# A change to a kernel

A Trainium2 kernel in raw Bass for eight cores. Each change is traced through the code before it is run; then its result is given, and at the end why.

## The inputs

The reference program's inputs, by name, type and shape, before any split over the cores:

~~~text
dense_ctx: float32 [1024, 16]
ids: int32 [1024, 39]
tbl_0: float32 [12500, 16]
tbl_1: float32 [125000, 16]
tbl_2: float32 [1250, 16]
tbl_3: float32 [1250, 16]
tbl_4: float32 [12500, 16]
tbl_5: float32 [1000, 16]
tbl_6: float32 [1250, 16]
tbl_7: float32 [12500, 16]
tbl_8: float32 [12500, 16]
tbl_9: float32 [125000, 16]
tbl_10: float32 [1250, 16]
tbl_11: float32 [12500, 16]
tbl_12: float32 [12500, 16]
tbl_13: float32 [125000, 16]
tbl_14: float32 [12500, 16]
tbl_15: float32 [1250, 16]
tbl_16: float32 [1250, 16]
tbl_17: float32 [1250, 16]
tbl_18: float32 [1000, 16]
tbl_19: float32 [1250, 16]
tbl_20: float32 [12500, 16]
tbl_21: float32 [12500, 16]
tbl_22: float32 [125000, 16]
tbl_23: float32 [125000, 16]
tbl_24: float32 [125000, 16]
tbl_25: float32 [1250, 16]
tbl_26: float32 [125000, 16]
tbl_27: float32 [125000, 16]
tbl_28: float32 [125000, 16]
tbl_29: float32 [1250, 16]
tbl_30: float32 [1250, 16]
tbl_31: float32 [1000, 16]
tbl_32: float32 [1250, 16]
tbl_33: float32 [125000, 16]
tbl_34: float32 [12500, 16]
tbl_35: float32 [1000, 16]
tbl_36: float32 [1250, 16]
tbl_37: float32 [12500, 16]
tbl_38: float32 [125000, 16]
W_top1: float32 [272, 512]
b_top1: float32 [512]
W_top2: float32 [512, 256]
b_top2: float32 [256]
W_top3: float32 [256, 1]
L0_rec_W0: float32 [1521, 128]
L0_rec_W1: float32 [4992, 128]
~~~

## The kernel

This version passes the check below. Parts that the changes do not touch are left out, as marked.

~~~python
import concourse.bass as bass
from concourse import mybir
from contextlib import ExitStack
import itertools
CORES = 8
BATCH, FIELDS, DIM, CIN = 1024 // CORES, 39, 16, 128
DENSE, HID1, HID2 = 16, 512, 256
P = 128
COLS = 512
CHUNK_B = COLS // DIM
CHUNKS = BATCH // CHUNK_B
BLOCKS = COLS // P
BLOCK_B = P // DIM
GW = FIELDS + 1
SPLIT = 3
NEAR_J = 10
NEAR_P = 125
NEAR_W = NEAR_J * DIM + 1
NEAR = 17
NEAR_PER_BANK = COLS // NEAR_W
# ... lines 21 to 23 left out
SPREAD_BANK = 3
NEAR_RUNS = [(0, 1, 3), (1, 1, 3), (2, 1, 3), (3, 2, 3), (5, 1, 2)]
SUMMED_BANKS = (1, 2)
EARLY = 27
LATE = FIELDS - EARLY
EARLY_ROWS = SPLIT * EARLY
ALL_ROWS = SPLIT * FIELDS
REPS = 6
# ... lines 32 to 53 stand in the diff
    points = list(itertools.product(range(3), repeat=3))
    at = {x: i for i, x in enumerate(points)}
    directions = [v for v in points if any(v) and next(c for c in v if c) == 1]
    quads, squared = [], set()
    for k, v in enumerate(directions):
        seen = set()
        for x in points:
            if x in seen:
# ... lines 62 to 65 left out
            quads.append((a, b, c, EARLY + k if k < LATE else a))
            if k >= LATE:
                squared.add(a)
    rest = [i for i in range(EARLY) if i not in squared]
    quads += [(a, a, b, b) for a, b in zip(rest[::2], rest[1::2])]
    quads += [(0, 0, 0, 0)] * (P - len(quads))
    pairs = [(a, b) for a in range(EARLY, FIELDS) for b in range(a, FIELDS)]
    pairs += [(EARLY, EARLY)] * (P - len(pairs))
# ... lines 74 to 88 stand in the diff
    M1, M2 = HID1 // P, HID2 // P
    ctx = ExitStack()
    with ctx:
        def sb(name, shape, dt=fp32):
            return ctx.enter_context(nc.sbuf_tensor(name, shape, dt))
        def sem(name):
            return ctx.enter_context(nc.semaphore(name))
        ids_sb = sb("ids_sb", [P, FIELDS], i32)
# ... lines 97 to 104 left out
        item = sb("item", [P, NEAR])
        item_mask = sb("item_mask", [P, NEAR, NEAR_J])
        emb = sb("emb", [P, FIELDS, DIM])
        parts = sb("parts", [P, DIM, ALL_ROWS], bf16)
        early_t = sb("early_t", [EARLY_ROWS, BATCH, DIM], bf16)
        all_t = sb("all_t", [ALL_ROWS, BATCH, DIM], bf16)
        kept = sb("kept", [P, CHUNKS, FIRST, COLS])
        masked = kept[:, 0:CHUNKS // 2, :, :].rearrange("p c r n -> p (c r n)")[:, 0:NEAR_BANKS * NEAR_PER_BANK * NEAR_J * DIM]\
# ... lines 113 to 125 stand in the diff
        gram = sb("gram", [P, GW, BATCH])
        room = gram[:, :, :].rearrange("p m b -> p (m b)")
        near_sb = room[:, 0:NEAR * NEAR_W].rearrange("p (t w) -> p t w", w=NEAR_W)
        distance = room[:, NEAR * NEAR_W:NEAR * (NEAR_W + BATCH)].rearrange("p (t b) -> p t b", b=BATCH)
        z2 = sb("z2", [P, BATCH])
        h1 = sb("h1", [P, M1, BATCH])
        h2 = sb("h2", [P, M2, BATCH])
        y_sb = sb("y_sb", [1, BATCH])
        sel_f = sb("sel_f", [ALL_ROWS, REPS * P + FIELDS])
        sel = sb("sel_b", [ALL_ROWS, REPS * P + FIELDS], bf16)
        id_f = sb("id_f", [P, P])
        id_b = sb("id_b", [P, P], bf16)
        mask = sb("mask", [P, BLOCK_B])
# ... lines 139 to 146 stand in the diff
        dense_sb = sb("dense_sb", [DENSE, BATCH])
        b1_sb = sb("b1_sb", [P, M1])
        wt2_sb = sb("wt2_sb", [P, M1, HID2])
# ... lines 150 to 168 stand in the diff
        def parts_ps(g):
            return banks[:, 6 + g, :].bitcast(bf16).rearrange("p (d b) -> p d b", b=P)
        ids_wide = banks[:, SPREAD_BANK:, :].rearrange("p k n -> p (k n)")[:, 0:NEAR * BATCH]\
            .rearrange("p (t b) -> p t b", b=BATCH)
        SUMMED = slice(SUMMED_BANKS[0] * NEAR_PER_BANK, (SUMMED_BANKS[-1] + 1) * NEAR_PER_BANK)
# ... lines 174 to 179 stand in the diff
        def h2_ps(m):
            return banks[:, (3, 6)[m], 0:BATCH]
        y_ps = banks[0:1, 7, 0:BATCH]
        ids_loaded = sem("ids_loaded")
        near_ids_loaded, near_sel_ready = sem("near_ids_loaded"), sem("near_sel_ready")
        near_ids_rounded, near_ids_split = sem("near_ids_rounded"), sem("near_ids_split")
        ids_spread = sem("ids_spread")
        near_loaded = [sem(f"near_loaded{i}") for i in range(len(NEAR_PIECES))]
        numbers_loaded, table_loaded = sem("numbers_loaded"), sem("table_loaded")
# ... lines 189 to 195 stand in the diff
        item_ready, item_mask_ready = sem("item_ready"), sem("item_mask_ready")
        masked_ready, near_done = sem("masked_ready"), sem("near_done")
        near_pe_summed = sem("near_pe_summed")
# ... lines 199 to 214 stand in the diff
        h1_summed, h2_summed = sem("h1_summed"), sem("h2_summed")
        h1_act, h1_dve, h2_act, h2_dve = sem("h1_act"), sem("h1_dve"), sem("h2_act"), sem("h2_dve")
        y_summed, y_ready = sem("y_summed"), sem("y_ready")
        def chunk_cols(parts_t, rows, c):
            return parts_t[0:rows, c * CHUNK_B:(c + 1) * CHUNK_B, :].rearrange("p b d -> p (b d)")
        def split_view(g):
            f0, f1, base, width = GROUPS[g]
            at = f0 if f0 < EARLY else f0 - EARLY
# ... lines 223 to 251 stand in the diff
            sp.dma_start(ids_sb[:, :], a["ids"]).then_inc(ids_loaded, 16)
            sp.dma_start(near_ids[:, :], a["near_ids"]).then_inc(near_ids_loaded, 16)
            sp.dma_start(numbers_sb[:, :], a["numbers"]).then_inc(numbers_loaded, 16)
            for i, (f0, f1) in enumerate(NEAR_PIECES):
                sp.dma_start(near_sb[:, f0:f1, :], a["near"][:, f0:f1, :]).then_inc(near_loaded[i], 16)
            sp.dma_start(id_f[:, :], a["ident"]).then_inc(id_loaded, 16)
            sp.dma_start(sel_f[:, :], a["sel"]).then_inc(sel_loaded, 16)
            sp.dma_start(w0a[:, :, :], a["w0a"]).then_inc(w0_loaded, 16)
# ... lines 260 to 266 stand in the diff
            sp.dma_start(dense_sb[:, :], a["dense_t"]).then_inc(top_loaded, 16)
            sp.dma_start(wt2_sb[:, :, :], a["wt2"].rearrange("(k p) n -> p k n", p=P)).then_inc(top_loaded, 16)
            sp.dma_start(b1_sb[:, :], a["b1"]).then_inc(top_loaded, 16)
            sp.dma_start(b2_sb[:, :], a["b2"]).then_inc(top_loaded, 16)
            sp.dma_start(wt3_sb[:, :], a["wt3"]).then_inc(top_loaded, 16)
            sp.wait_ge(y_ready, 1)
            sp.dma_start(out.rearrange("b a -> a b"), y_sb[:, :]).then_inc(y_stored, 16)
            sp.wait_ge(y_stored, 16)
        @block.gpsimd
        def _(pool):
            pool.wait_ge(ids_loaded, 16)
# ... lines 278 to 294 stand in the diff
                                        mask[:, None, :, None].broadcast_to([P, BLOCKS, BLOCK_B, FIELDS]),
                                        ALU.mult).then_inc(diag_ready, 1)
# ... lines 297 to 315 stand in the diff
                dst = e if step == 0 else part[2]
                nc.vector.tensor_tensor(dst, e, part[step], ALU.subtract).then_inc(rest_split, 1)
            def parts_copy(turn, piece, rows, dst):
                dve.wait_ge(parts_turned, 2 * turn + 2)
# ... lines 320 to 331 stand in the diff
                nc.vector.tensor_scalar(one_hot[:, f0:f1, :], distance[:, f0:f1, :], NEAR_J / 2, None,
                                        ALU.is_lt).then_inc(one_hot_ready, 1)
            def near_item(n):
                bank0, count, k = NEAR_RUNS[n]
                f0, f1 = bank0 * NEAR_PER_BANK, bank0 * NEAR_PER_BANK + count * k
                first_rows = banks[:, bank0:bank0 + count, 0:k * NEAR_W].rearrange(
                    "p a (t w) -> p a t w", w=NEAR_W)[:, :, :, NEAR_W - 1]
                dve.wait_ge(near_picked, bank0 + count)
                nc.vector.tensor_tensor(item[:, f0:f1].rearrange("p (a t) -> p a t", t=k),
                                        ids_near[:, f0:f1].rearrange("p (a t) -> p a t", t=k), first_rows,
                                        ALU.subtract).then_inc(item_ready, 1)
# ... lines 343 to 350 left out
            def near_mask(n, bank):
                k, b0 = NEAR_RUNS[n][2], bank * NEAR_PER_BANK
                rows = near_ps(bank, k)[:, :, 0:NEAR_J * DIM].rearrange("p t (j d) -> p t j d", d=DIM)
                dve.wait_ge(item_mask_ready, n + 1)
                nc.vector.tensor_tensor(masked[:, bank, 0:k, :, :], rows,
                                        item_mask[:, b0:b0 + k, :, None].broadcast_to([P, k, NEAR_J, DIM]),
                                        ALU.mult).then_inc(masked_ready, 1)
            def near_sum(n, bank):
                k, b0 = NEAR_RUNS[n][2], bank * NEAR_PER_BANK
                dve.wait_ge(masked_ready, bank + 1)
                nc.vector.tensor_reduce(emb[:, b0:b0 + k, :],
                                        masked[:, bank, 0:k, :, :].rearrange("p t j d -> p t d j"),
                                        AXIS.X, ALU.add).then_inc(near_done, 1)
# ... lines 364 to 371 left out
            nc.vector.tensor_tensor(near_ids_parts[32:64, :], near_ids[32:64, :], near_ids_hi[32:64, :],
                                    ALU.subtract).then_inc(near_ids_split, 1)
# ... lines 374 to 398 left out
            rest(0, 0)
            near_sum(4, 5)
            dve.wait_ge(early_gathered, 16 * (EARLY - NEAR))
            rest(1, 0)
            rest(0, 1)
            rest(2, 0)
            rest(3, 0)
            rest(1, 1)
# ... lines 407 to 452 stand in the diff
            dve.wait_ge(h2_summed, 2)
            nc.vector.tensor_scalar(h2[:, 1, :], h2_ps(1), b2_sb[:, 1:2], 0.0, ALU.add, ALU.max).then_inc(h2_dve, 1)
# ... lines 455 to 474 stand in the diff
                    act.wait_ge(rest_split, SPLIT_STEPS.index((g, 0)) + 1)
                nc.scalar.copy(part[step], e).then_inc(rounded, 1)
            def parts_copy(turn, piece, rows, dst):
                act.wait_ge(parts_turned, 2 * turn + 1)
# ... lines 479 to 490 stand in the diff
                nc.scalar.copy(emb_t[:, c0:c1, :, :], emb_t_ps(i)).then_inc(emb_t_copied, 1)
            def gram_copy(c, q):
                act.wait_ge(gram_ready, c * BLOCKS + q + 1)
                b0 = c * CHUNK_B + q * BLOCK_B
                nc.scalar.copy(gram[:, :, b0:b0 + BLOCK_B],
                               block_ps(c, q).rearrange("p (b m) -> p m b", m=GW)).then_inc(gram_copied, 1)
            act.wait_ge(warm_ready, 1)
            nc.scalar.activation(table_load[:, :], warm[0:1, 0:1], ACT.Abs).then_inc(table_loaded, 1)
            act.wait_ge(numbers_loaded, 16)
            for i, (f0, f1) in enumerate(NEAR_PIECES):
# ... lines 501 to 504 left out
            nc.scalar.copy(sel[:, :], sel_f[:, :]).then_inc(sel_ready, 1)
            act.wait_ge(id_loaded, 16)
            nc.scalar.copy(id_b[:, :], id_f[:, :]).then_inc(id_ready, 1)
            act.wait_ge(near_pe_summed, 1)
            nc.scalar.copy(emb[:, SUMMED, :], near_sum_ps).then_inc(near_copied, 1)
            act.wait_ge(near_copied, 1)
            act.wait_ge(near_done, 1)
            round_parts(0, 0)
            act.wait_ge(early_gathered, 16 * (EARLY - NEAR))
            round_parts(1, 0)
            round_parts(0, 1)
            act.wait_ge(near_done, 3)
            round_parts(2, 0)
            act.wait_ge(near_done, NEAR_BANKS - len(SUMMED_BANKS))
            round_parts(3, 0)
            round_parts(1, 1)
# ... lines 521 to 583 stand in the diff
                act.wait_ge(h1_summed, m + 1)
                nc.scalar.activation(h1[:, m, :], h1_ps(m), ACT.Relu, bias=b1_sb[:, m:m + 1]).then_inc(h1_act, 1)
            act.wait_ge(h2_summed, 1)
            nc.scalar.activation(h2[:, 0, :], h2_ps(0), ACT.Relu, bias=b2_sb[:, 0:1]).then_inc(h2_act, 1)
            act.wait_ge(y_summed, 1)
            nc.scalar.copy(y_sb[:, :], y_ps).then_inc(y_ready, 1)
        @block.tensor
        def _(pe):
            def turn_parts(turn, rows):
                for g in range(2):
# ... lines 594 to 634 stand in the diff
                    for q in range(BLOCKS):
                        mm = nc.tensor.matmul(emb_t_ps(i)[:, c - c0, q, :],
                                              chunk_cols(all_t, ALL_ROWS, c)[:, q * P:(q + 1) * P],
# ... lines 638 to 654 stand in the diff
                nc.tensor.matmul(h1_ps(m), wt1_d[:, m * P:(m + 1) * P], dense_sb[:, :], start=True, stop=False)
            def keep_warm(bank, count):
                for _ in range(count):
                    nc.tensor.matmul(banks[:, bank, :], warm[:, 0:P], warm[:, :], start=True, stop=True)
            pe.wait_ge(warm_ready, 1)
            keep_warm(0, WARM_START)
            pe.wait_ge(near_ids_split, 2)
            pe.wait_ge(near_sel_ready, 1)
# ... lines 663 to 665 left out
            keep_warm(0, WARM_SPREAD)
            for i, (f0, f1) in enumerate(NEAR_PIECES):
                pe.wait_ge(near_loaded[i], 16)
                pe.wait_ge(one_hot_ready, i + 1)
                for f in range(f0, f1):
                    bank, t = divmod(f, NEAR_PER_BANK)
                    mm = nc.tensor.matmul(banks[:, bank, t * NEAR_W:(t + 1) * NEAR_W], one_hot[:, f, :], near_sb[:, f, :],
                                          start=True, stop=True)
                    if f + 1 == NEAR or (f + 1) % NEAR_PER_BANK == 0:
                        mm.then_inc(near_picked, 1)
            pe.wait_ge(id_loaded, 16)
            pe.wait_ge(masked_ready, SUMMED_BANKS[-1] + 1)
            for j in range(NEAR_J):
# ... lines 679 to 692 stand in the diff
            replicate(0, 1)
            replicate(0, 2)
# ... lines 695 to 772 stand in the diff
                mm = nc.tensor.matmul(z2_ps, w1_sb[:, m, :], gram[:, m, :], start=(m == 0), stop=(m == FIELDS - 1))
            mm.then_inc(z2_ready, 1)
            for m in range(M1):
                nc.tensor.matmul(h1_ps(m), wt1_z[:, 0, m * P:(m + 1) * P], gram[:, FIELDS, :], start=False, stop=False)
            pe.wait_ge(z2_copied, 1)
            for m in range(M1):
                nc.tensor.matmul(h1_ps(m), wt1_z[:, 1, m * P:(m + 1) * P], z2[:, :],
                                 start=False, stop=True).then_inc(h1_summed, 1)
            for m in range(M2):
                for j in range(M1):
                    if m == 0:
                        pe.wait_ge(h1_dve if j % 2 else h1_act, j // 2 + 1)
                    mm = nc.tensor.matmul(h2_ps(m), wt2_sb[:, j, m * P:(m + 1) * P], h1[:, j, :],
                                          start=(j == 0), stop=(j == M1 - 1))
                mm.then_inc(h2_summed, 1)
            for j in range(M2):
                pe.wait_ge(h2_dve if j else h2_act, 1)
                mm = nc.tensor.matmul(y_ps, wt3_sb[:, j:j + 1], h2[:, j, :], start=(j == 0), stop=(j == M2 - 1))
            mm.then_inc(y_summed, 1)
def pair_rows(np, rows):
    none = FIELDS * FIELDS
    return_ab, return_ba = np.full((P, TILES), none), np.full((P, TILES), none)
    seen = set()
    for t, (r, s) in enumerate(PRODUCTS):
        for i in range(P):
            f, g = rows[r][i], rows[s][i]
            if (min(f, g), max(f, g)) in seen:
                continue
            seen.add((min(f, g), max(f, g)))
            return_ab[i, t] = f * FIELDS + g
            if f != g:
                return_ba[i, t] = g * FIELDS + f
    assert len(seen) == FIELDS * (FIELDS + 1) // 2
    return return_ab, return_ba
def kernel(**inputs):
# ... lines 808 to 811 left out
    sizes = [inputs[f"tbl_{f}"].shape[0] for f in range(FIELDS)]
    near_fields = [f for f in range(FIELDS) if sizes[f] <= NEAR_P * NEAR_J]
    order = near_fields + [f for f in range(FIELDS) if f not in near_fields]
# ... lines 815 to 817 left out
    for t, f in enumerate(near_fields):
# ... lines 819 to 825 left out
    rows = field_rows()
    sel = np.zeros((ALL_ROWS, REPS * P + FIELDS), np.float32)
    for part in range(SPLIT):
        for r in range(REPS):
            for i in range(P):
                sel[part_row(rows[r][i], part), r * P + i] = 1.0
        for f in range(FIELDS):
            sel[part_row(f, part), REPS * P + f] = 1.0
    block_mask = np.zeros((P, BLOCK_B), np.float32)
    for b in range(BLOCK_B):
        block_mask[b * DIM:(b + 1) * DIM, b] = 1.0
    w0 = inputs["L0_rec_W0"].reshape(FIELDS, FIELDS, CIN)[order][:, order].reshape(FIELDS * FIELDS, CIN)
    w0 = np.concatenate([w0, np.zeros((1, CIN), np.float32)])
    ab, ba = pair_rows(np, rows)
    w1 = inputs["L0_rec_W1"].reshape(FIELDS, CIN, CIN)[order]
    shared = {
# ... lines 842 to 845 left out
        "sel": sel, "ident": np.eye(P, dtype=np.float32), "block_mask": block_mask,
        "w0a": w0[ab], "w0b": w0[ba],
# ... lines 848 to 855 left out
    for core in range(CORES):
# ... lines 857 to 868 left out
~~~

## The check

Each version is built for the chip and then run in the instruction-level simulator with its race detector on. The run must end, and the outputs must be finite and agree with the reference within bounds. A version can fail by a data race, a semaphore race, a deadlock, NaN or inf, wrong values, a read of memory that it has not written, or a refusal by the build. The simulator fills memory that was never written with NaN and refuses most reads of bytes that still belong to an earlier tile.

## Change 1, to the kernel above

~~~diff
--- before.py
+++ after.py
@@ -32,22 +32,24 @@
 PRODUCTS = [(0, 1), (0, 2), (1, 2), (0, 3), (1, 3), (2, 3), (4, 5)]
 FIRST, SECOND = 3, 4
 TILES = FIRST + SECOND
-PIECES = [(c, 0, BLOCKS) for c in range(CHUNKS - 1)] + [(CHUNKS - 1, 0, BLOCKS // 2), (CHUNKS - 1, BLOCKS // 2, BLOCKS)]
 EARLY_TILES = [(c, t) for c in range(CHUNKS) for t in range(FIRST)]
 LATE_TILES = [(c, t) for c in range(CHUNKS) for t in range(FIRST, TILES)]
-TILE_ORDER = [(0, 0), (0, 1), (0, 2), (1, 0), (1, 1), (2, 0), (1, 2), (2, 1), (3, 0), (2, 2), (3, 2), (3, 1)] + LATE_TILES
-LATE_WHOLE = [(0, 5), (0, 6), (1, 6)]
-HALVED = [(2, 1), (2, 2), (3, 1), (3, 2)] + [x for x in LATE_TILES if x not in LATE_WHOLE]
-POOL_EARLY = [(2, 1), (3, 1), (3, 2)]
-POOL_PRODUCTS = POOL_EARLY + [(0, 3), (0, 6), (1, 6), (2, 6), (3, 4), (3, 6)]
-DVE_PRODUCTS = [(0, 0), (0, 1), (0, 2), (1, 0), (1, 1), (1, 2), (2, 0), (2, 2), (3, 0)] + \
-    [x for x in LATE_TILES if x not in POOL_PRODUCTS]
-WHOLE = [x for x in TILE_ORDER if x not in HALVED]
-WHOLE_SLOTS, HI_SLOTS, RAW_SLOTS = 4, 5, 7
-WARM_START, WARM_SPREAD, WARM_NEAR, WARM_TURNED = 7, 1, 14, 3
+TILE_ORDER = EARLY_TILES + LATE_TILES
+PROD_SLOTS = 16
+REP_BANK = {(0, 0): 4, (0, 1): 5, (0, 2): 3, (1, 0): 2, (1, 1): 4, (1, 2): 5, (2, 0): 6, (2, 1): 7,
+            (2, 2): 4, (3, 0): 5, (3, 1): 6, (3, 2): 7,
+            (0, 3): 4, (0, 4): 5, (0, 5): 5, (1, 3): 6, (1, 4): 5, (1, 5): 5,
+            (2, 3): 4, (2, 4): 5, (2, 5): 5, (3, 3): 6, (3, 4): 5, (3, 5): 5}
+KEPT_ORDER = [(c, r) for c in range(CHUNKS) for r in range(FIRST)] + [(c, 4) for c in range(CHUNKS)]
+REP_ORDER = [(0, 0), (0, 1), (0, 2), (1, 0), (1, 1), (1, 2), (2, 0), (2, 1), (2, 2), (3, 0), (3, 1), (3, 2)] + \
+    [(c, r) for c in range(CHUNKS) for r in range(FIRST, REPS)]
+GRAM_BANK = [[7, 0, 7, 0], [7, 1, 0, 7], [7, 2, 1, 0], [7, 3, 4, 6]]
+WARM_START, WARM_SPREAD, WARM_NEAR, WARM_TURNED = 7, 1, 7, 3
+LATE_A = 35
 GROUPS = [(0, 9, 0, EARLY), (NEAR, EARLY, 0, EARLY), (9, 15, 0, EARLY), (15, NEAR, 0, EARLY),
-          (EARLY, FIELDS, EARLY_ROWS, LATE)]
-SPLIT_STEPS = [(0, 0), (1, 0), (0, 1), (2, 0), (3, 0), (1, 1), (2, 1), (3, 1), (4, 0), (4, 1)]
+          (EARLY, LATE_A, EARLY_ROWS, LATE), (LATE_A, FIELDS, EARLY_ROWS, LATE)]
+SPLIT_STEPS = [(0, 0), (1, 0), (0, 1), (2, 0), (3, 0), (1, 1), (2, 1), (3, 1), (4, 0), (4, 1), (5, 0), (5, 1)]
+EARLY_STEPS = 8
 def part_row(field, part):
     return part * EARLY + field if field < EARLY else EARLY_ROWS + part * LATE + field - EARLY
 def field_rows():
@@ -74,15 +76,10 @@
     return [[q[r] for q in quads] for r in range(4)] + [[p[r] for p in pairs] for r in range(2)]
 def tile_done(c, t):
     return TILE_ORDER.index((c, t)) + 1
-def rep_number(c, r):
-    return c * FIRST + r if r < FIRST else (CHUNKS + c) * FIRST + r - FIRST
-REP_ORDER = sorted(((c, r) for c in range(CHUNKS) for r in range(REPS)), key=lambda x: rep_number(*x))
-DVE_KEPT = [(0, 1)]
-ACT_KEPT = [x for x in REP_ORDER if x not in DVE_KEPT]
-def product_done(c, t):
-    return (POOL_PRODUCTS if (c, t) in POOL_PRODUCTS else DVE_PRODUCTS).index((c, t)) + 1
-def halved_tile_done(h):
-    return tile_done(*HALVED[h])
+def rep_done(c, r):
+    return REP_ORDER.index((c, r)) + 1
+def gram_done(c, q):
+    return c * BLOCKS + q + 1
 def build(nc, a, tables, out):
     fp32, fp32r, bf16, i32 = mybir.dt.float32, mybir.dt.float32r, mybir.dt.bfloat16, mybir.dt.int32
     ALU, ACT, AXIS = mybir.AluOpType, mybir.ActivationFunctionType, mybir.AxisListType
@@ -113,13 +110,9 @@
             .rearrange("p (k t j d) -> p k t j d", t=NEAR_PER_BANK, j=NEAR_J, d=DIM)
         one_hot = kept[:, CHUNKS // 2:, :, :].rearrange("p c r n -> p (c r n)")[:, 0:NEAR * BATCH]\
             .rearrange("p (t b) -> p t b", b=BATCH)
-        kept_late = sb("kept_late", [P, 2, FIRST, COLS])
-        whole = sb("whole", [P, WHOLE_SLOTS, COLS])
-        raw = sb("raw", [P, RAW_SLOTS, COLS])
-        hi = sb("hi", [P, HI_SLOTS, COLS], fp32r)
-        lo = sb("lo", [P, HI_SLOTS, COLS], fp32r)
-        x1 = sb("x1", [P, 2, COLS])
-        x1_t = sb("x1_t", [P, 2, BLOCKS, CIN])
+        kept_late = sb("kept_late", [P, CHUNKS, COLS])
+        prod = sb("prod", [P, PROD_SLOTS, COLS])
+        x1_t = sb("x1_t", [P, CHUNKS, BLOCKS, CIN])
         emb_t = sb("emb_t", [P, CHUNKS, BLOCKS, FIELDS])
         emb_diag = sb("emb_diag", [P, CHUNKS, BLOCKS, BLOCK_B, GW])
         warm = sb("warm", [P, COLS], bf16)
@@ -139,8 +132,6 @@
         w0a = sb("w0a_sb", [P, TILES, CIN])
         w0b = sb("w0b_sb", [P, TILES, CIN])
         w0 = sb("w0", [P, TILES, CIN])
-        w0_hi = sb("w0_hi", [P, TILES, CIN], fp32r)
-        w0_lo = sb("w0_lo", [P, TILES, CIN], fp32r)
         w1_sb = sb("w1_sb", [P, FIELDS, CIN])
         wt1_z = sb("wt1_z", [P, 2, HID1])
         wt1_d = sb("wt1_d", [DENSE, HID1])
@@ -150,19 +141,16 @@
         b2_sb = sb("b2_sb", [P, M2])
         wt3_sb = sb("wt3_sb", [P, M2])
         banks = ctx.enter_context(nc.psum_tensor("banks", [P, 8, COLS], fp32))
-        def x1_ps(c):
-            return banks[:, c, :]
-        def rep_ps(n):
-            return banks[:, 4 + n % 2, :]
-        def x1_t_ps(i):
-            _, q0, q1 = PIECES[i]
-            return banks[:, 6 if i < CHUNKS else 4, 0:(q1 - q0) * CIN].rearrange("p (q o) -> p q o", o=CIN)
+        def x1_t_ps(c, q):
+            return banks[:, c, q * CIN:(q + 1) * CIN]
+        def rep_ps(c, r):
+            return banks[:, REP_BANK[c, r], :]
         EMB_T_CHUNKS = [(0, 3), (3, 4)]
         def emb_t_ps(i):
             c0, c1 = EMB_T_CHUNKS[i]
             return banks[:, 6 + i, 0:(c1 - c0) * BLOCKS * FIELDS].rearrange("p (c q m) -> p c q m", q=BLOCKS, m=FIELDS)
         def block_ps(c, q):
-            return banks[:, c if q % 2 else 7, 0:BLOCK_B * GW]
+            return banks[:, GRAM_BANK[c][q], 0:BLOCK_B * GW]
         HALF_D = DIM // 2
         COPIED = [[slice(0, CHUNK_B), slice(CHUNK_B, 2 * CHUNK_B), slice(2 * CHUNK_B, BATCH)],
                   [slice(0, CHUNK_B), slice(CHUNK_B, BATCH)]]
@@ -174,6 +162,9 @@
         near_sum_ps = banks[:, 6, 0:len(SUMMED_BANKS) * NEAR_PER_BANK * DIM].rearrange("p (t d) -> p t d", d=DIM)
         def near_ps(bank, k):
             return banks[:, bank, 0:k * NEAR_W].rearrange("p (t w) -> p t w", w=NEAR_W)
+        w0b_ps = [banks[:, 0, 0:COLS], banks[:, 1, 0:TILES * CIN - COLS]]
+        w0_flat, w0a_flat, w0b_flat = (x[:, :, :].rearrange("p t o -> p (t o)") for x in (w0, w0a, w0b))
+        W0_PIECES = [(0, COLS), (COLS, TILES * CIN)]
         z2_ps = banks[:, 4, 0:BATCH]
         def h1_ps(m):
             return banks[:, (0, 1, 2, 5)[m], 0:BATCH]
@@ -189,7 +180,8 @@
         sel_loaded, id_loaded, mask_loaded = sem("sel_loaded"), sem("id_loaded"), sem("mask_loaded")
         w0_loaded, w1_loaded, top_loaded = sem("w0_loaded"), sem("w1_loaded"), sem("top_loaded")
         y_stored = sem("y_stored")
-        early_gathered, late_gathered = sem("early_gathered"), sem("late_gathered")
+        early_gathered = sem("early_gathered")
+        late_gathered = [sem(f"late_gathered{i}") for i in range(2)]
         ids_near_ready, warm_ready = sem("ids_near_ready"), sem("warm_ready")
         distance_ready, one_hot_ready = sem("distance_ready"), sem("one_hot_ready")
         near_picked = sem("near_picked")
@@ -199,16 +191,13 @@
         near_copied = sem("near_copied")
         rounded, rest_split = sem("rounded"), sem("rest_split")
         sel_ready, id_ready, diag_ones = sem("sel_ready"), sem("id_ready"), sem("diag_ones")
-        w0_summed, w0_hi_ready, w0_lo_ready = sem("w0_summed"), sem("w0_hi_ready"), sem("w0_lo_ready")
+        w0b_passed, w0_summed = sem("w0b_passed"), sem("w0_summed")
         parts_turned = sem("parts_turned")
         parts_t_ready = [sem(f"parts_t_ready{i}") for i in range(2)]
         parts_t_act_ready = [sem(f"parts_t_act_ready{i}") for i in range(2)]
         rep_ready = sem("rep_ready")
-        kept_ready, kept_dve_ready = sem("kept_ready"), sem("kept_dve_ready")
-        prod_ready, pool_prod_ready = sem("prod_ready"), sem("pool_prod_ready")
-        hi_ready, lo_ready = sem("hi_ready"), sem("lo_ready")
-        tile_added = sem("tile_added")
-        x1_copied, x1_turned, x1_t_copied = sem("x1_copied"), sem("x1_turned"), sem("x1_t_copied")
+        kept_ready, prod_ready = sem("kept_ready"), sem("prod_ready")
+        tile_added, x1_t_copied = sem("tile_added"), sem("x1_t_copied")
         emb_turned, emb_t_copied, diag_ready = sem("emb_turned"), sem("emb_t_copied"), sem("diag_ready")
         gram_ready, gram_copied = sem("gram_ready"), sem("gram_copied")
         z2_ready, z2_copied = sem("z2_ready"), sem("z2_copied")
@@ -223,29 +212,13 @@
             part = [parts[:, :, base + s * width + at:base + s * width + at + f1 - f0] for s in range(SPLIT)]
             return emb[:, f0:f1, :].rearrange("p f d -> p d f"), part
         def kept_rep(c, r):
-            return kept[:, c, r, :] if r < FIRST else kept_late[:, c % 2, r - FIRST, :]
+            return kept[:, c, r, :] if r < FIRST else kept_late[:, c, :]
+        def prod_of(c, t):
+            return prod[:, TILE_ORDER.index((c, t)) % PROD_SLOTS, :]
         def wait_kept(engine, c, r):
-            if (c, r) in DVE_KEPT:
-                engine.wait_ge(kept_dve_ready, DVE_KEPT.index((c, r)) + 1)
-            else:
-                engine.wait_ge(kept_ready, ACT_KEPT.index((c, r)) + 1)
-        def product(engine, ops, c, t, done):
-            r, s = PRODUCTS[t]
-            wait_kept(engine, c, r)
-            wait_kept(engine, c, s)
-            if (c, t) in WHOLE:
-                n = WHOLE.index((c, t))
-                if n >= WHOLE_SLOTS:
-                    engine.wait_ge(tile_added, tile_done(*WHOLE[n - WHOLE_SLOTS]))
-                dst = whole[:, n % WHOLE_SLOTS, :]
-            else:
-                h = HALVED.index((c, t))
-                if h >= RAW_SLOTS:
-                    engine.wait_ge(lo_ready, h - RAW_SLOTS + 1)
-                dst = raw[:, h % RAW_SLOTS, :]
-            ops.tensor_tensor(dst, kept_rep(c, r), kept_rep(c, s), ALU.mult).then_inc(done, 1)
+            engine.wait_ge(kept_ready, KEPT_ORDER.index((c, r)) + 1)
         def wait_product(engine, c, t):
-            engine.wait_ge(pool_prod_ready if (c, t) in POOL_PRODUCTS else prod_ready, product_done(c, t))
+            engine.wait_ge(prod_ready, tile_done(c, t))
         block = ctx.enter_context(nc.Block())
         @block.sync
         def _(sp):
@@ -260,7 +233,8 @@
             sp.dma_start(w0b[:, :, :], a["w0b"]).then_inc(w0_loaded, 16)
             sp.dma_start(mask[:, :], a["block_mask"]).then_inc(mask_loaded, 16)
             sp.wait_ge(early_gathered, 16 * (EARLY - NEAR))
-            sp.wait_ge(late_gathered, 16 * LATE)
+            sp.wait_ge(late_gathered[0], 16 * (LATE_A - EARLY))
+            sp.wait_ge(late_gathered[1], 16 * (FIELDS - LATE_A))
             sp.dma_start(w1_sb[:, :, :], a["w1"]).then_inc(w1_loaded, 16)
             sp.dma_start(wt1_z[:, :, :], a["wt1"][0:2 * P, :].rearrange("(k p) n -> p k n", p=P)).then_inc(top_loaded, 16)
             sp.dma_start(wt1_d[:, :], a["wt1"][2 * P:2 * P + DENSE, :]).then_inc(top_loaded, 16)
@@ -278,17 +252,12 @@
             for f in range(NEAR, FIELDS):
                 pool.indirect_dma_start(emb[:, f, :], None, tables[f - NEAR],
                                         bass.IndirectOffsetOnAxis(ap=ids_sb[:, f:f + 1], axis=0)
-                                        ).then_inc(early_gathered if f < EARLY else late_gathered, 16)
+                                        ).then_inc(early_gathered if f < EARLY else late_gathered[0 if f < LATE_A else 1], 16)
             pool.wait_ge(mask_loaded, 16)
             for c in range(CHUNKS):
                 nc.gpsimd.tensor_copy(emb_diag[:, c, :, :, FIELDS],
                                       mask[:, None, :].broadcast_to([P, BLOCKS, BLOCK_B])).then_inc(diag_ones, 1)
-            for c, t in POOL_EARLY:
-                product(pool, nc.gpsimd, c, t, pool_prod_ready)
             for c in range(CHUNKS):
-                for t in range(FIRST, TILES):
-                    if (c, t) in POOL_PRODUCTS:
-                        product(pool, nc.gpsimd, c, t, pool_prod_ready)
                 pool.wait_ge(emb_t_copied, 1 if c < EMB_T_CHUNKS[0][1] else 2)
                 nc.gpsimd.tensor_tensor(emb_diag[:, c, :, :, 0:FIELDS],
                                         emb_t[:, c, :, None, :].broadcast_to([P, BLOCKS, BLOCK_B, FIELDS]),
@@ -297,19 +266,16 @@
         @block.vector
         def _(dve):
             def multiply(c, t):
-                if (c, t) in DVE_PRODUCTS:
-                    product(dve, nc.vector, c, t, prod_ready)
-            def keep(c, r):
-                n = rep_number(c, r)
-                dve.wait_ge(rep_ready, n + 1)
-                nc.vector.tensor_copy(kept_rep(c, r), rep_ps(n)).then_inc(kept_dve_ready, 1)
-            def low_part(c, t):
-                if (c, t) in WHOLE:
-                    return
-                h = HALVED.index((c, t))
-                dve.wait_ge(hi_ready, h + 1)
-                nc.vector.tensor_tensor(lo[:, h % HI_SLOTS, :], raw[:, h % RAW_SLOTS, :],
-                                        hi[:, h % HI_SLOTS, :].bitcast(fp32), ALU.subtract).then_inc(lo_ready, 1)
+                r, s = PRODUCTS[t]
+                n = TILE_ORDER.index((c, t))
+                wait_kept(dve, c, r)
+                if (c, s) in KEPT_ORDER:
+                    wait_kept(dve, c, s)
+                else:
+                    dve.wait_ge(rep_ready, rep_done(c, s))
+                if n >= PROD_SLOTS:
+                    dve.wait_ge(tile_added, n - PROD_SLOTS + 1)
+                nc.vector.tensor_tensor(prod_of(c, t), kept_rep(c, r), rep_ps(c, s), ALU.mult).then_inc(prod_ready, 1)
             def rest(g, step):
                 e, part = split_view(g)
                 dve.wait_ge(rounded, SPLIT_STEPS.index((g, step)) + 1)
@@ -320,12 +286,6 @@
                 b = COPIED[turn][piece]
                 nc.vector.tensor_copy(dst[:, b, HALF_D:DIM],
                                       parts_ps(1)[0:rows, :, b].rearrange("p d b -> p b d")).then_inc(parts_t_ready[turn], 1)
-            def x1_t_copy(i):
-                c, q0, q1 = PIECES[i]
-                dve.wait_ge(x1_turned, i + 1)
-                if c >= 2:
-                    dve.wait_ge(gram_ready, (c - 1) * BLOCKS)
-                nc.vector.tensor_copy(x1_t[:, c % 2, q0:q1, :], x1_t_ps(i)).then_inc(x1_t_copied, 1)
             def near_hot(i):
                 f0, f1 = NEAR_PIECES[i]
                 dve.wait_ge(distance_ready, i + 1)
@@ -407,46 +367,32 @@
             rest(2, 1)
             rest(3, 1)
             dve.wait_ge(w0_loaded, 32)
-            nc.vector.tensor_tensor(w0[:, :, :], w0a[:, :, :], w0b[:, :, :], ALU.add).then_inc(w0_summed, 1)
+            for i, (k0, k1) in enumerate(W0_PIECES):
+                dve.wait_ge(w0b_passed, i + 1)
+                nc.vector.tensor_tensor(w0_flat[:, k0:k1], w0a_flat[:, k0:k1], w0b_ps[i], ALU.add).then_inc(w0_summed, 1)
             parts_copy(0, 0, EARLY_ROWS, early_t)
-            keep(0, 1)
             parts_copy(0, 1, EARLY_ROWS, early_t)
             multiply(0, 0)
             parts_copy(0, 2, EARLY_ROWS, early_t)
             multiply(0, 1)
             multiply(0, 2)
-            multiply(1, 0)
-            multiply(1, 1)
-            multiply(1, 2)
-            dve.wait_ge(w0_hi_ready, 1)
-            nc.vector.tensor_tensor(w0_lo[:, :, :], w0[:, :, :], w0_hi[:, :, :].bitcast(fp32),
-                                    ALU.subtract).then_inc(w0_lo_ready, 1)
-            multiply(2, 0)
-            multiply(2, 2)
-            dve.wait_ge(late_gathered, 16 * LATE)
+            for c in range(1, CHUNKS - 1):
+                for t in range(FIRST):
+                    multiply(c, t)
+            dve.wait_ge(late_gathered[0], 16 * (LATE_A - EARLY))
             rest(4, 0)
+            multiply(3, 0)
             rest(4, 1)
-            multiply(3, 0)
-            low_part(2, 1)
+            multiply(3, 1)
+            multiply(3, 2)
+            dve.wait_ge(late_gathered[1], 16 * (FIELDS - LATE_A))
+            rest(5, 0)
+            rest(5, 1)
             parts_copy(1, 0, ALL_ROWS, all_t)
             parts_copy(1, 1, ALL_ROWS, all_t)
-            low_part(2, 2)
-            low_part(3, 1)
-            low_part(3, 2)
             for c in range(CHUNKS):
-                if c:
-                    low_part(c - 1, 6)
-                multiply(c, 3)
-                if c >= 2:
-                    x1_t_copy(c - 2)
-                multiply(c, 4)
-                multiply(c, 5)
-                low_part(c, 3)
-                low_part(c, 4)
-                low_part(c, 5)
-            low_part(CHUNKS - 1, 6)
-            for i in range(CHUNKS - 2, len(PIECES)):
-                x1_t_copy(i)
+                for t in range(FIRST, TILES):
+                    multiply(c, t)
             for m in range(1, M1, 2):
                 dve.wait_ge(h1_summed, m + 1)
                 nc.vector.tensor_scalar(h1[:, m, :], h1_ps(m), b1_sb[:, m:m + 1], 0.0, ALU.add, ALU.max).then_inc(h1_dve, 1)
@@ -455,20 +401,8 @@
         @block.scalar
         def _(act):
             def keep(c, r):
-                n = rep_number(c, r)
-                act.wait_ge(rep_ready, n + 1)
-                if r >= FIRST and c >= 2:
-                    for products in POOL_PRODUCTS, DVE_PRODUCTS:
-                        wait_product(act, *[x for x in products if x[0] == c - 2 and x[1] >= FIRST][-1])
-                nc.scalar.copy(kept_rep(c, r), rep_ps(n)).then_inc(kept_ready, 1)
-            def high_part(c, t):
-                if (c, t) in WHOLE:
-                    return
-                h = HALVED.index((c, t))
-                wait_product(act, c, t)
-                if h >= HI_SLOTS:
-                    act.wait_ge(tile_added, halved_tile_done(h - HI_SLOTS))
-                nc.scalar.copy(hi[:, h % HI_SLOTS, :], raw[:, h % RAW_SLOTS, :]).then_inc(hi_ready, 1)
+                act.wait_ge(rep_ready, rep_done(c, r))
+                nc.scalar.copy(kept_rep(c, r), rep_ps(c, r)).then_inc(kept_ready, 1)
             def round_parts(g, step):
                 e, part = split_view(g)
                 if step:
@@ -479,12 +413,9 @@
                 b = COPIED[turn][piece]
                 nc.scalar.copy(dst[:, b, 0:HALF_D],
                                parts_ps(0)[0:rows, :, b].rearrange("p d b -> p b d")).then_inc(parts_t_act_ready[turn], 1)
-            def x1_copy(i):
-                c, q0, q1 = PIECES[i]
+            def x1_t_copy(c):
                 act.wait_ge(tile_added, tile_done(c, TILES - 1))
-                if c >= 2:
-                    act.wait_ge(x1_turned, c - 1)
-                nc.scalar.copy(x1[:, c % 2, q0 * P:q1 * P], x1_ps(c)[:, q0 * P:q1 * P]).then_inc(x1_copied, 1)
+                nc.scalar.copy(x1_t[:, c, :, :].rearrange("p q o -> p (q o)"), banks[:, c, :]).then_inc(x1_t_copied, 1)
             def emb_t_copy(i):
                 c0, c1 = EMB_T_CHUNKS[i]
                 act.wait_ge(emb_turned, i + 1)
@@ -521,63 +452,43 @@
             round_parts(2, 1)
             round_parts(3, 1)
             parts_copy(0, 0, EARLY_ROWS, early_t)
-            act.wait_ge(w0_summed, 1)
-            nc.scalar.copy(w0_hi[:, :, :], w0[:, :, :]).then_inc(w0_hi_ready, 1)
             keep(0, 0)
+            keep(0, 1)
             parts_copy(0, 1, EARLY_ROWS, early_t)
+            keep(0, 2)
             parts_copy(0, 2, EARLY_ROWS, early_t)
-            keep(0, 2)
-            keep(1, 0)
-            keep(1, 1)
-            keep(1, 2)
-            keep(2, 0)
-            keep(2, 1)
-            keep(2, 2)
+            for c in range(1, CHUNKS - 1):
+                for r in range(FIRST):
+                    keep(c, r)
+            act.wait_ge(late_gathered[0], 16 * (LATE_A - EARLY))
+            round_parts(4, 0)
             keep(3, 0)
-            act.wait_ge(late_gathered, 16 * LATE)
-            round_parts(4, 0)
             keep(3, 1)
             round_parts(4, 1)
             keep(3, 2)
-            high_part(2, 1)
-            high_part(2, 2)
+            act.wait_ge(late_gathered[1], 16 * (FIELDS - LATE_A))
+            round_parts(5, 0)
+            round_parts(5, 1)
             parts_copy(1, 0, ALL_ROWS, all_t)
             parts_copy(1, 1, ALL_ROWS, all_t)
-            high_part(3, 1)
-            keep(0, 3)
-            high_part(3, 2)
             keep(0, 4)
             emb_t_copy(0)
             emb_t_copy(1)
-            high_part(0, 3)
-            keep(0, 5)
-            high_part(0, 4)
-            high_part(0, 5)
-            high_part(0, 6)
-            for c in range(CHUNKS - 1):
-                keep(c + 1, 3)
-                keep(c + 1, 4)
-                high_part(c + 1, 3)
-                keep(c + 1, 5)
-                high_part(c + 1, 4)
-                if c:
-                    gram_copy(c - 1, 0)
-                high_part(c + 1, 5)
-                if c:
-                    gram_copy(c - 1, 1)
-                x1_copy(c)
-                high_part(c + 1, 6)
-                if c:
-                    gram_copy(c - 1, 2)
-                    gram_copy(c - 1, 3)
-            gram_copy(CHUNKS - 2, 0)
-            gram_copy(CHUNKS - 2, 1)
-            x1_copy(CHUNKS - 1)
-            x1_copy(CHUNKS)
-            gram_copy(CHUNKS - 2, 2)
-            gram_copy(CHUNKS - 2, 3)
+            keep(1, 4)
+            x1_t_copy(0)
+            keep(2, 4)
             for q in range(BLOCKS):
-                gram_copy(CHUNKS - 1, q)
+                gram_copy(0, q)
+            x1_t_copy(1)
+            keep(3, 4)
+            for q in range(BLOCKS):
+                gram_copy(1, q)
+            x1_t_copy(2)
+            x1_t_copy(3)
+            for q in range(BLOCKS):
+                gram_copy(2, q)
+            for q in range(BLOCKS):
+                gram_copy(3, q)
             act.wait_ge(z2_ready, 1)
             nc.scalar.copy(z2[:, :], z2_ps).then_inc(z2_copied, 1)
             for m in range(0, M1, 2):
@@ -594,41 +505,26 @@
                     for d in range(HALF_D):
                         mm = nc.tensor.transpose(parts_ps(g)[0:rows, d, :], parts[:, g * HALF_D + d, 0:rows], id_b[:, :])
                     mm.then_inc(parts_turned, 1)
+            def rep_consumed(c, r):
+                if (c, r) in KEPT_ORDER:
+                    wait_kept(pe, c, r)
+                last = [t for t in range(TILES) if PRODUCTS[t][1] == r]
+                if last:
+                    wait_product(pe, c, last[-1])
             def replicate(c, r):
-                n = rep_number(c, r)
-                if n >= 2:
-                    wait_kept(pe, *REP_ORDER[n - 2])
+                earlier = [x for x in REP_ORDER[:REP_ORDER.index((c, r))] if REP_BANK[x] == REP_BANK[c, r]]
+                if earlier:
+                    rep_consumed(*earlier[-1])
                 src, rows = (early_t, EARLY_ROWS) if r < FIRST else (all_t, ALL_ROWS)
-                nc.tensor.matmul(rep_ps(n), sel[0:rows, r * P:(r + 1) * P], chunk_cols(src, rows, c),
+                nc.tensor.matmul(rep_ps(c, r), sel[0:rows, r * P:(r + 1) * P], chunk_cols(src, rows, c),
                                  start=True, stop=True).then_inc(rep_ready, 1)
             def add_tile(c, t):
-                start, stop = t == 0, t == TILES - 1
-                if (c, t) in WHOLE:
-                    pe.wait_ge(w0_summed, 1)
-                    wait_product(pe, c, t)
-                    mm = nc.tensor.matmul(x1_ps(c), w0[:, t, :], whole[:, WHOLE.index((c, t)) % WHOLE_SLOTS, :],
-                                          start=start, stop=stop)
-                else:
-                    h = HALVED.index((c, t))
-                    pe.wait_ge(w0_lo_ready, 1)
-                    pe.wait_ge(hi_ready, h + 1)
-                    nc.tensor.matmul(x1_ps(c), w0_lo[:, t, :], hi[:, h % HI_SLOTS, :], start=start, stop=False)
-                    nc.tensor.matmul(x1_ps(c), w0_hi[:, t, :], hi[:, h % HI_SLOTS, :], start=False, stop=False)
-                    pe.wait_ge(lo_ready, h + 1)
-                    mm = nc.tensor.matmul(x1_ps(c), w0_hi[:, t, :], lo[:, h % HI_SLOTS, :], start=False, stop=stop)
+                pe.wait_ge(w0_summed, len(W0_PIECES))
+                wait_product(pe, c, t)
+                for q in range(BLOCKS):
+                    mm = nc.tensor.matmul(x1_t_ps(c, q), prod_of(c, t)[:, q * P:(q + 1) * P], w0[:, t, :],
+                                          start=(t == 0 and q == 0), stop=(t == TILES - 1 and q == BLOCKS - 1))
                 mm.then_inc(tile_added, 1)
-            def turn_x1(i):
-                c, q0, q1 = PIECES[i]
-                pe.wait_ge(x1_copied, i + 1)
-                if i == 0:
-                    pe.wait_ge(emb_t_copied, 1)
-                elif i < CHUNKS:
-                    pe.wait_ge(x1_t_copied, i)
-                else:
-                    wait_kept(pe, CHUNKS - 1, REPS - 2)
-                for q in range(q0, q1):
-                    mm = nc.tensor.transpose(x1_t_ps(i)[:, q - q0, :], x1[:, c % 2, q * P:(q + 1) * P], id_f[:, :])
-                mm.then_inc(x1_turned, 1)
             def turn_emb(i):
                 c0, c1 = EMB_T_CHUNKS[i]
                 for c in range(c0, c1):
@@ -638,17 +534,17 @@
                                               sel[:, REPS * P:REPS * P + FIELDS], start=True, stop=True)
                 mm.then_inc(emb_turned, 1)
             def gram_block(c, q):
-                for i, (piece_c, q0, _) in enumerate(PIECES):
-                    if (piece_c, q0) == (c, q):
-                        pe.wait_ge(x1_t_copied, i + 1)
+                pe.wait_ge(x1_t_copied, c + 1)
                 pe.wait_ge(diag_ready, c + 1)
-                if q == 0 and c == 0:
+                before = [(k, b) for k in range(CHUNKS) for b in range(BLOCKS)
+                          if (k, b) < (c, q) and GRAM_BANK[k][b] == GRAM_BANK[c][q]]
+                if before:
+                    pe.wait_ge(gram_copied, gram_done(*before[-1]))
+                elif GRAM_BANK[c][q] == 7:
                     pe.wait_ge(emb_t_copied, 2)
-                elif q == 0:
-                    pe.wait_ge(gram_copied, c * BLOCKS - 1)
-                elif q >= 2:
-                    pe.wait_ge(gram_copied, c * BLOCKS + q - 1)
-                nc.tensor.matmul(block_ps(c, q), x1_t[:, c % 2, q, :],
+                elif GRAM_BANK[c][q] >= 4:
+                    wait_product(pe, CHUNKS - 1, TILES - 1)
+                nc.tensor.matmul(block_ps(c, q), x1_t[:, c, q, :],
                                  emb_diag[:, c, q, :, :].rearrange("p b m -> p (b m)"),
                                  start=True, stop=True).then_inc(gram_ready, 1)
             def dense_part(m):
@@ -679,14 +575,15 @@
                 mm = nc.tensor.matmul(near_sum_ps, id_f[:, :], masked[:, SUMMED_BANKS[0]:SUMMED_BANKS[-1] + 1, :, j, :]
                                       .rearrange("p k t d -> p (k t) d"), start=(j == 0), stop=(j == NEAR_J - 1))
             mm.then_inc(near_pe_summed, 1)
+            pe.wait_ge(w0_loaded, 32)
+            for i, (k0, k1) in enumerate(W0_PIECES):
+                nc.tensor.matmul(w0b_ps[i], id_f[:, :], w0b_flat[:, k0:k1], start=True, stop=True).then_inc(w0b_passed, 1)
             keep_warm(7, WARM_NEAR)
             pe.wait_ge(id_ready, 1)
-            pe.wait_ge(rest_split, len(SPLIT_STEPS) - 2)
+            pe.wait_ge(rest_split, EARLY_STEPS)
             turn_parts(0, EARLY_ROWS)
             pe.wait_ge(sel_ready, 1)
-            keep_warm(0, WARM_TURNED)
-            pe.wait_ge(parts_t_ready[0], 1)
-            pe.wait_ge(parts_t_act_ready[0], 1)
+            keep_warm(2, WARM_TURNED)
             pe.wait_ge(parts_t_ready[0], 1)
             pe.wait_ge(parts_t_act_ready[0], 1)
             replicate(0, 0)
@@ -695,78 +592,60 @@
             pe.wait_ge(parts_t_ready[0], 2)
             pe.wait_ge(parts_t_act_ready[0], 2)
             replicate(1, 0)
+            replicate(1, 1)
             add_tile(0, 0)
-            replicate(1, 1)
             replicate(1, 2)
             add_tile(0, 1)
             pe.wait_ge(parts_t_ready[0], 3)
             pe.wait_ge(parts_t_act_ready[0], 3)
             replicate(2, 0)
+            replicate(2, 1)
             add_tile(0, 2)
-            replicate(2, 1)
             add_tile(1, 0)
             replicate(2, 2)
+            add_tile(1, 1)
+            add_tile(1, 2)
             replicate(3, 0)
-            add_tile(1, 1)
             replicate(3, 1)
+            add_tile(2, 0)
             replicate(3, 2)
-            add_tile(2, 0)
-            add_tile(1, 2)
+            add_tile(2, 1)
+            add_tile(2, 2)
             pe.wait_ge(rest_split, len(SPLIT_STEPS))
+            wait_product(pe, 3, 2)
             turn_parts(1, ALL_ROWS)
-            add_tile(2, 1)
-            pe.wait_ge(parts_t_ready[1], 1)
-            pe.wait_ge(parts_t_act_ready[1], 1)
+            add_tile(3, 0)
+            add_tile(3, 1)
+            add_tile(3, 2)
+            pe.wait_ge(parts_t_ready[1], 2)
+            pe.wait_ge(parts_t_act_ready[1], 2)
             replicate(0, 3)
             replicate(0, 4)
-            add_tile(3, 0)
-            pe.wait_ge(parts_t_ready[1], 2)
-            pe.wait_ge(parts_t_act_ready[1], 2)
             turn_emb(0)
             turn_emb(1)
             replicate(0, 5)
-            add_tile(2, 2)
-            add_tile(3, 2)
-            add_tile(3, 1)
             pe.wait_ge(diag_ones, CHUNKS)
-            for c in range(CHUNKS - 1):
-                replicate(c + 1, 3)
-                replicate(c + 1, 4)
+            for c in range(CHUNKS):
+                if c + 1 < CHUNKS:
+                    if c == 0:
+                        pe.wait_ge(emb_t_copied, 1)
+                    replicate(c + 1, 3)
                 add_tile(c, 3)
+                add_tile(c, 4)
+                if c + 1 < CHUNKS:
+                    replicate(c + 1, 4)
+                add_tile(c, 5)
+                add_tile(c, 6)
+                if c + 1 < CHUNKS:
+                    replicate(c + 1, 5)
                 if c:
-                    turn_x1(c - 1)
-                add_tile(c, 4)
-                replicate(c + 1, 5)
-                add_tile(c, 5)
-                if c:
-                    gram_block(c - 1, 0)
-                    gram_block(c - 1, 1)
-                add_tile(c, 6)
-                if c:
-                    gram_block(c - 1, 2)
-                    gram_block(c - 1, 3)
-            add_tile(CHUNKS - 1, 3)
-            turn_x1(CHUNKS - 2)
-            add_tile(CHUNKS - 1, 4)
-            add_tile(CHUNKS - 1, 5)
-            gram_block(CHUNKS - 2, 0)
-            gram_block(CHUNKS - 2, 1)
-            add_tile(CHUNKS - 1, 6)
-            gram_block(CHUNKS - 2, 2)
-            turn_x1(CHUNKS - 1)
-            gram_block(CHUNKS - 2, 3)
-            turn_x1(CHUNKS)
-            gram_block(CHUNKS - 1, 0)
-            gram_block(CHUNKS - 1, 1)
+                    for q in range(BLOCKS):
+                        gram_block(c - 1, q)
+            for q in range(BLOCKS):
+                gram_block(CHUNKS - 1, q)
             pe.wait_ge(top_loaded, 7 * 16)
-            pe.wait_ge(gram_copied, (CHUNKS - 1) * BLOCKS)
-            wait_kept(pe, CHUNKS - 1, REPS - 1)
-            dense_part(0)
-            gram_block(CHUNKS - 1, 2)
-            gram_block(CHUNKS - 1, 3)
-            dense_part(1)
-            dense_part(2)
-            dense_part(3)
+            for m in range(M1):
+                dense_part(m)
             pe.wait_ge(gram_copied, CHUNKS * BLOCKS)
             pe.wait_ge(w1_loaded, 16)
             for m in range(FIELDS):
~~~

### Trace

**Step 1. Inventory of the diff.**
- Constants: `REP_BANK`, `KEPT_ORDER`, `REP_ORDER`, `GRAM_BANK`, `LATE_A` = 35, and a sixth group with 12 `SPLIT_STEPS`. The halved/whole split and the Pool products go.
- SBUF: `kept_late` is resized, `prod` (16 slots) is new, `x1_t` has 4 chunks, and `whole`, `raw`, `hi`, `lo`, `x1`, `w0_hi`, `w0_lo` go.
- PSUM: `x1_t_ps` in banks 0–3, `rep_ps` by table, `block_ps` by table, `w0b_ps` in banks 0 and 1.
- Semaphores: `late_gathered` becomes two, `w0b_passed` is new, and the hi/lo/x1 and `kept_dve_ready`/`pool_prod_ready` ones go.
- Pool, vector, scalar and tensor streams: products all on VectorE reading one PSUM factor, x1 built already transposed, waits before `dense_part` removed.

**Step 2. Space.** Removed per partition: 12288 + 8192 + 14336 + 10240 + 10240 + 4096 + 4096 + 7168 = 70656 bytes. Added: 8192 + 32768 + 8192 = 49152. The total shrinks.

**Step 3. w0 through PSUM.** `nc.tensor.matmul(w0b_ps[i], id_f[:, :], w0b_flat[:, k0:k1], ...)` writes 512 columns of bank 0 and 384 of bank 1. Could VectorE still be reading near rows there? `pe.wait_ge(masked_ready, SUMMED_BANKS[-1] + 1)` is a wait for 3, so masks 0, 1 and 2 are finished. `id_loaded` is waited before. VectorE adds after `w0b_passed`, with one SBUF and one PSUM input, which is legal. `add_tile(0, 0)` overwrites bank 0 only after `w0_summed` reaches 2.

**Step 4. Accumulation in one bank.** `add_tile` puts four 128-column outputs in bank c with `start=(t == 0 and q == 0)`. Does q = 1 add to stale data? The Trainium skill says a `first_mm` matmul clears the written-bits of the whole 2 KiB bank on the quadrants it writes, and a later matmul overwrites where the bit is clear. All 128 partitions are written, so q = 1..3 overwrite at t = 0 and add from t = 1. Shapes: `prod` slice [128,128] as stationary, `w0[:, t, :]` [128,128], result (b d) by CIN, the layout `x1_t` needs.

**Step 5. Early replicas.** Banks run 4, 5, 3, 2, 4, 5, 6, 7, 4, 5, 6, 7.
- (0,2) in bank 3 and (1,0) in bank 2 follow `rest_split` 8, which comes after the near work on VectorE.
- (1,1) reuses bank 4 after `kept` (0,0). (1,2) reuses bank 5 after `kept` (0,1) and product (0,0).
- (2,0) and (2,1) overwrite banks 6 and 7 after both parts semaphores reach 3.
- (3,2) reuses bank 7 after product (2,0).

Could ScalarE and VectorE read one replica bank together? `multiply` waits for `kept` of s as well when s is 1 or 2, so VectorE starts after the copy. Replicas 3 and 5 have only VectorE as reader.
`x1_t` bank 2 first meets replica (1,0): `add_tile(2, 0)` waits for product (2,0), which follows `kept` (2,0), later than `kept` (1,0). Bank 3 closes the same way through product (3,0).

**Step 6. Late parts and a possible cycle.** Fields 27–34 make 8 gathers and 35–38 make 4, matching both waits. ScalarE runs round(4,0), keep(3,0), keep(3,1), round(4,1), keep(3,2), round(5,0), round(5,1); VectorE runs rest(4,0), product (3,0), rest(4,1), products (3,1) and (3,2), rest(5,0), rest(5,1). round(4,1) needs `rest_split` 9, given by rest(4,0); product (3,0) needs keep(3,1), issued before it. TensorE waits for `rest_split` 12 after replicating (3,2). No cycle. `wait_product(pe, 3, 2)` then frees banks 6 and 7 for the second turn.

**Step 7. Late loop.** At c = 0, `replicate(1, 3)` takes bank 6 after `emb_t_copied` 1. `replicate(1, 4)` takes bank 5 after product (0,6), whose n is 15, so no slot wait. At c = 1, product (1,3) is n = 16 and waits `tile_added` 1, which TensorE gave long before. `replicate(2, 5)` needs keep(2,4), which follows `x1_t_copy(0)` with `tile_added` 16. At c = 2, `replicate(3, 5)` needs keep(3,4), behind gram copies of chunk 0, whose blocks were issued at c = 1. The counts match `TILE_ORDER`, `KEPT_ORDER` and `REP_ORDER`, and the chain progresses.

**Step 8. Gram banks.** `GRAM_BANK` rows are [7,0,7,0], [7,1,0,7], [7,2,1,0], [7,3,4,6]. Block (0,1) in bank 0 follows `x1_t_copied` 1; (1,2) in bank 0 waits `gram_copied` 4; (2,0) waits 8; (2,1) in bank 2 needs `x1_t_copied` 3; (2,2) in bank 1 waits 6; (2,3) in bank 0 waits 7. Block (3,0) waits for `gram_done(2, 0)` = 9. Block (3,1) in bank 3 needs only `x1_t_copied` 4; (3,2) in bank 4 and (3,3) in bank 6 need product (3,6). So TensorE leaves its gram blocks having observed `gram_copied` 9 and no more.

**Step 9. Removed wait in front of `dense_part`.** The old code had `pe.wait_ge(gram_copied, (CHUNKS - 1) * BLOCKS)`, a wait for 12, before `dense_part(0)`. The new code has `pe.wait_ge(top_loaded, 7 * 16)` and then `for m in range(M1): dense_part(m)`. The body of `dense_part` is one matmul with `start=True` into `h1_ps(m)`, banks 0, 1, 2, 5, with no wait.
Who still reads those banks? Blocks (2,3), (2,2) and (2,1) lie in banks 0, 1 and 2, and are read by ScalarE's `gram_copy(2, 3)`, `gram_copy(2, 2)` and `gram_copy(2, 1)`, giving counts 12, 11 and 10. Is any of them ordered before the dense matmuls? `top_loaded` comes from loads on the sync queue, unrelated to ScalarE. `x1_t_copied` 4 precedes these copies on ScalarE. Product (3,6) is VectorE's. The wait for `CHUNKS * BLOCKS` stands after `dense_part`. Nothing orders them.

**Step 10. Consequence.** TensorE may write columns 0–127 of bank 0 while, or before, ScalarE reads the 320 columns of block (2,3). The Trainium skill names a TensorE write against a ScalarE read of one bank and quadrant as a collision. Bank 5 is safe, since replica (3,5) was read by product (3,6). `z2_ps` in bank 4 follows `gram_copied` 16, so it closes.

**Step 11. Forecast.** Deadlock, space and accumulation all close. The fault is the lost wait for 12: dense writes to banks 0, 1 and 2 are unordered with three gram copies. The race detector should report it, ahead of any comparison of values that the overwritten gram blocks might spoil.

Verdict before the run: it fails with a data race (chance of passing: 5 in 100).

### Result

The version failed with a data race.

~~~text
PsumBankConflict: PSUM bank conflict (core 0): PE WRITE(banks) and the earlier Activation READ(banks) both use PSUM bank 2, partitions 0-31, and nothing orders them: the earlier instruction is Activation instruction #56 and engine PE is only synchronized with Activation instructions through #55.
Prior Instruction I-478 : ACT TensorCopy wait:S[gram_ready]>=10 out=[dt.float32@gram_set+72:[[5120, 128], [128, 40], [1, 8]]] in=[dt.float32@banks_set+1024:[[4096, 128], [1, 40], [40, 8]]]  update:S[gram_copied]++1
Current Instruction I-921 :  PE Matmult out=[dt.float32@banks_set+1024:[[4096, 128], [1, 128]]] in=[dt.float32@dense_sb_set:[[128, 16], [1, 128]], dt.float32@wt1_d_set+256:[[512, 16], [1, 128]]] start_tensor_calc=True stop_tensor_calc=False tile_size=(32, 128) tile_position=(0, 0) 
~~~

## Trying a fix

Step 9 found this. The message's `gram_ready` >= 10 and `gram_set+72` are `gram_copy(2, 1)`; `wt1_d_set+256` is `dense_part(2)`, bank 2. Activation #55 is `gram_copy(2, 0)`, count 9. One restored wait for 12 covers banks 0, 1 and 2.

~~~diff
--- before.py
+++ after.py
@@ -645,4 +645,5 @@
                 gram_block(CHUNKS - 1, q)
             pe.wait_ge(top_loaded, 7 * 16)
+            pe.wait_ge(gram_copied, (CHUNKS - 1) * BLOCKS)
             for m in range(M1):
                 dense_part(m)
~~~

Count 12 comes from `gram_copy(2, 3)`, the last ScalarE read of banks 0, 1 and 2 before the dense writes; bank 5 is already released by product (3,6). All chunk 2 and 3 gram blocks are issued before the wait, and ScalarE's copies need nothing later from TensorE, so no cycle arises. No space changes. The remaining risk is a second fault at the tail or in a value comparison that the race hid. Chance of passing: 92 in 100.

The patched version passed the check.

The run confirms that the wait for 12 closes the race and that nothing else fails the check, values included; the patched version was not run on a chip. It cures the fault by restoring the dropped wait. `dense_part(2)` needs copy 10, `dense_part(1)` copy 11, and `dense_part(3)` in bank 5 none of the chunk 2 copies. But `dense_part(0)` is issued first on TensorE and itself needs copy 12, so in the printed order waits per `m` would let nothing start earlier. They would do so only if the calls were also reordered; that form was not tried.

## Why change 1 failed

The rule that decides is the check's own: a TensorE write and a ScalarE read in one PSUM bank and quadrant need an order between them. Before the change, the wait for `(CHUNKS - 1) * BLOCKS` copies supplied it. On a chip, the Trainium skill's PSUM page makes the two at once a collision, and an early write overwrites 128 of a block's 320 columns before they are copied. How often they would meet was not run.

The trace in hindsight. Steps 8 and 9 decided it, by setting the count that TensorE had observed against those of the copies still open. The failing run bears out the bank 2 pair; the gap at banks 0 and 1 follows from the code, and step 10 illustrated with bank 0, which the message does not name.

A recount agrees on 70656 bytes removed and 49152 added, on the `GRAM_BANK` waits 4, 8, 6, 7 and 9, and on product (0,6) being n = 15.

Step 3 argues from the masks alone; that the reads by `near_item` in banks 0 and 1 are over as well leans partly on left-out lines that give `item_mask_ready`. The failing run stopped before any comparison of values, so it left step 4's accumulation untested. The patched version ran to its end with values within bounds, which supports step 4, and it shows neither a deadlock in steps 6 and 7 nor a further race.

To carry over. When PSUM banks are reassigned and a wait is dropped in the same change, list each later writer of a bank with the last reader now in it, and compare the semaphore count the writer's engine has actually waited for with that reader's count. An order that comes through another semaphore serves as well, as the wait for product (3,6) does for bank 5.
